# A change to a kernel

A Trainium2 kernel in Tile. Each change is traced through the code before it is run; then its result is given, and at the end why.

## The inputs

From the reference program:

~~~python
kernel_name = 'mk_gnn_ffn_d2_gnn_r16_5cc8e7'
~~~

The reference program's inputs, by name, type and shape:

~~~text
x: float32 [6250, 256]
src: int32 [100000]
dst: int32 [100000]
edge_type_8: int32 [100000]
edge_weight: float32 [100000]
L0_gnn_W: float32 [256, 256]
L0_gnn_b: float32 [256]
L0_gnn_W1: float32 [256, 256]
L0_gnn_b1: float32 [256]
L0_gnn_W2: float32 [256, 256]
L0_gnn_b2: float32 [256]
L0_ffn_router_w: float32 [8, 256]
L0_ffn_w1: float32 [8, 256, 256]
L0_ffn_b1: float32 [8, 256]
L0_ffn_w2: float32 [8, 256, 256]
L0_ffn_b2: float32 [8, 256]
L1_gnn_weight: float32 [8, 256, 256]
L1_gnn_h_bias: float32 [256]
L1_gnn_loop_weight: float32 [256, 256]
L1_ffn_router_w1: float32 [256, 128]
L1_ffn_router_b1: float32 [128]
L1_ffn_router_w2: float32 [128, 6]
L1_ffn_router_b2: float32 [6]
L1_ffn_expert_w1: float32 [6, 256, 256]
L1_ffn_expert_b1: float32 [6, 256]
L1_ffn_expert_w2: float32 [6, 256, 256]
L1_ffn_expert_b2: float32 [6, 256]
L1_ffn_expert_w3: float32 [6, 256, 256]
L1_ffn_expert_b3: float32 [6, 256]
~~~

## The kernel

This version passes the check below. Parts that the changes do not touch are left out, as marked.

~~~python
import math
from contextlib import ExitStack
import concourse.bass as bass
import concourse.tile as tile
from concourse import mybir
from concourse._compat import with_exitstack
# ... lines 7 to 24 stand in the diff
@with_exitstack
def gnn_ffn_kernel(ctx: ExitStack, tc: tile.TileContext, a, out):
# ... lines 27 to 33 stand in the diff
    def psum_mm(name):
        return p_mm.tile([128, 512], F32, tag="mm", name=name)
    def psum_sm(name):
        return p_sm.tile([128, 512], F32, tag="sm", name=name)
    ed = ctx.enter_context(tc.tile_pool(name="ed", bufs=1))
# ... lines 39 to 61 stand in the diff
    nc.vector.tensor_scalar(ident, jp, 0.0, None, op0=OP.is_equal)
    before = const.tile([128, 128], F32, name="before")
    nc.vector.tensor_scalar(before, jp, 0.0, None, op0=OP.is_gt)
    ones = const.tile([128, 128], F32, name="ones")
    nc.vector.memset(ones, 1.0)
    lanes_i = const.tile([128, 128], I32, name="lanes_i")
    nc.gpsimd.iota(lanes_i, pattern=[[1, 128]], base=0, channel_multiplier=0)
    lanes = const.tile([128, 128], F32, name="lanes")
    nc.vector.tensor_copy(lanes, lanes_i)
    rev_i = const.tile([128, 1, 8], I32, name="rev_i")
# ... lines 72 to 81 stand in the diff
    for name in (
        "L0_gnn_b",
        "L0_gnn_b1",
        "L0_ffn_b1",
        "L1_ffn_router_b1",
        "L1_ffn_expert_b1",
        "L1_ffn_expert_b2",
    ):
        ap = a[name]
        k = math.prod(ap.shape) // 128
        v = ap.rearrange("e (k f) -> (e k) f", f=128) if len(ap.shape) == 2 else ap.rearrange("(k f) -> k f", f=128)
        nc.sync.dma_start(rows[n : n + k, :], v)
        col0[name] = n
        n += k
    cols = const.tile([128, 48], F32, name="cols")
    pr = psum_sm("p_rows")
    nc.tensor.transpose(pr[:, :48], rows, ident[:48, :48])
    nc.vector.tensor_copy(cols, pr[:, :48])
    def col(name, i=0):
        j = col0[name] + i
        return cols[:, j : j + 1]
    def load_w(pool, name, tag=None):
        w = pool.tile([128, 2, a[name].shape[1]], F32, name=f"w_{name}", tag=tag or f"w_{name}")
        nc.sync.dma_start(w, a[name].rearrange("(k p) f -> p k f", p=128))
        return w
    def load_row(name):
        n = a[name].shape[-1]
# ... lines 109 to 224 stand in the diff
        o = const.tile(shape, F32, name=f"{name}_o")
        nc.scalar.activation(h, v, AF.Sqrt)
        nc.vector.reciprocal(r, h)
        nc.vector.tensor_mul(h, r, r)
        nc.vector.tensor_mul(h, h, v)
        nc.vector.tensor_scalar(h, h, -0.5, 1.5, op0=OP.mult, op1=OP.add)
        nc.vector.tensor_mul(o, r, h)
        return o
    def ln_stats(s):
        mv = const.tile([128, NT, 2], F32, name=f"mv{s}")
        for t in range(NT):
            st = work.tile([128, 6], F32, name=f"st{s}_{t}", tag="st", bufs=3)
            nc.vector.bn_stats(st, X[:, t, :])
            nc.vector.bn_aggr(mv[:, t, :], st)
        ve = const.tile([128, NT], F32, name=f"ve{s}")
        nc.vector.tensor_scalar(ve, mv[:, :, 1], EPS, None, op0=OP.add)
        return mv, rsqrt(f"ln{s}", ve, [128, NT])
    def normed(s, t, stats):
        mv, rstd = stats
        xn = work.tile([128, D], F32, name=f"xn{s}_{t}", tag="xn", bufs=3)
        nc.vector.tensor_scalar(
            xn, X[:, t, :], mv[:, t, 0:1], rstd[:, t : t + 1], op0=OP.subtract, op1=OP.mult
        )
        return xn
    def transpose_to(name, dest, x, bias=None):
        pt = p_tr.tile([128, 2, 128], F32, tag="tr", name=f"pt_{name}")
        for k in range(2):
            nc.tensor.transpose(pt[:, k, :], x[:, k * 128 : (k + 1) * 128], ident)
        if bias is None:
            nc.scalar.copy(dest, pt)
        else:
            for k in range(2):
                nc.scalar.activation(dest[:, k, :], pt[:, k, :], AF.Identity, bias=bias[k])
    def dense_T(name, w, xT, ncols, func, bias, dest):
        for f in range(2):
            ps = psum_mm(f"ph_{name}_{f}")
            for k in range(2):
                nc.tensor.matmul(
                    ps[:, :ncols],
                    w[:, k, f * 128 : (f + 1) * 128],
                    xT[:, k, :ncols],
                    start=(k == 0),
# ... lines 267 to 322 stand in the diff
    b2 = load_row("L0_gnn_b2")
    for g, n in GROUPS:
        hT = mlp.tile([128, 2, 512], F32, name=f"h7T{g}", tag="actT")
        for t in range(g, g + n):
            h7 = work.tile([128, D], F32, name=f"h7_{t}", tag="xn", bufs=3)
            nc.vector.tensor_scalar(h7, acc[:, t * D : (t + 1) * D], dinv[:, t : t + 1], None, op0=OP.mult)
            j = (t - g) * 128
            transpose_to(f"h7_{t}", hT[:, :, j : j + 128], h7, [col("L0_gnn_b", 0), col("L0_gnn_b", 1)])
        uT = mlp.tile([128, 2, 512], F32, name=f"uT{g}", tag="hid")
        dense_T(f"g1_{g}", w1, hT, n * 128, AF.Relu, [col("L0_gnn_b1", f) for f in range(2)], uT)
        for t in range(g, g + n):
            j = (t - g) * 128
            ps = psum_mm(f"pg2_{t}")
            for k in range(2):
                nc.tensor.matmul(ps[:, :D], uT[:, k, j : j + 128], w2[:, k, :], start=(k == 0), stop=False)
            nc.tensor.matmul(ps[:, :D], ones[0:1, :], b2, start=False, stop=True)
            nc.vector.tensor_add(X[:, t, :], X[:, t, :], ps[:, :D])
    graph0.close()
    def top(s, pool, p, n_e, pm, oh):
        key = pool.tile([128, NT, 8], F32, name=f"key{s}", tag="rt_k", bufs=1)[:, :, :n_e]
        km = pool.tile([128, NT], F32, name=f"km{s}", tag="rt_m", bufs=1)
        nc.vector.tensor_reduce(pm, p, axis=AX.X, op=OP.max)
        nc.vector.tensor_tensor(key, p, pm[:, :, None].to_broadcast([128, NT, n_e]), OP.is_equal)
        nc.vector.tensor_tensor(key, key, rev[:, :, :n_e].to_broadcast([128, NT, n_e]), OP.mult)
        nc.vector.tensor_reduce(km, key, axis=AX.X, op=OP.max)
        nc.vector.tensor_tensor(oh, key, km[:, :, None].to_broadcast([128, NT, n_e]), OP.is_equal)
    def route(s, pool, L, n_e, again):
        shape = [128, NT, n_e]
        def wide(x):
            return x[:, :, None].to_broadcast(shape)
        def small(name):
            return pool.tile([128, NT], F32, name=f"{name}{s}", tag=f"rt_{name}", bufs=1)
        oh1 = pool.tile([128, NT, 8], F32, name=f"oh1_{s}", tag="rt_o1", bufs=1)[:, :, :n_e]
        oh2 = pool.tile([128, NT, 8], F32, name=f"oh2_{s}", tag="rt_o2", bufs=1)[:, :, :n_e]
        C = pool.tile([128, NT, 8], F32, name=f"C{s}", bufs=1)[:, :, :n_e]
        mx, pm1, pm2, r, wa, wb = (small(x) for x in ("mx", "pm1", "pm2", "r", "wa", "wb"))
        nc.vector.tensor_reduce(mx, L, axis=AX.X, op=OP.max)
        nc.vector.tensor_tensor(L, L, wide(mx), OP.subtract)
        nc.scalar.activation(L, L, AF.Exp)
        nc.vector.tensor_reduce(mx, L, axis=AX.X, op=OP.add)
        nc.vector.reciprocal(r, mx)
        nc.vector.tensor_tensor(L, L, wide(r), OP.mult)
        top(f"{s}a", pool, L, n_e, pm1, oh1)
        nc.vector.scalar_tensor_tensor(L, oh1, -2.0, L, op0=OP.mult, op1=OP.add)
        top(f"{s}b", pool, L, n_e, pm2, oh2)
        if again:
            nc.vector.tensor_sub(r, pm2, pm1)
            nc.scalar.activation(wb, r, AF.Exp)
            nc.vector.tensor_scalar(r, wb, 1.0, None, op0=OP.add)
# ... lines 372 to 379 left out
        nc.vector.tensor_tensor(oh1, oh1, wide(wa), OP.mult)
        nc.vector.tensor_tensor(oh2, oh2, wide(wb), OP.mult)
        nc.vector.tensor_add(C, oh1, oh2)
        return C
    def mix_biases(s, C, n_e, b):
        for t in range(NT):
            pc = psum_sm(f"pc{s}_{t}")
            nc.tensor.transpose(pc[:n_e, :128], C[:, t, :], ident)
            cT = work.tile([8, 128], F32, name=f"cT{s}_{t}", tag="cT")
            nc.scalar.copy(cT[:n_e], pc[:n_e, :128])
            ps = psum_mm(f"pcb{s}_{t}")
            nc.tensor.matmul(ps[:, :D], cT[:n_e], b, start=True, stop=True)
            nc.vector.tensor_add(X[:, t, :], X[:, t, :], ps[:, :D])
    def mix(s, t, e, C, hT, j, w):
        ps = psum_mm(f"py{s}_{t}_{e}")
        for k in range(2):
            nc.tensor.matmul(ps[:, :D], hT[:, k, j : j + 128], w[:, k, :], start=(k == 0), stop=(k == 1))
        nc.vector.scalar_tensor_tensor(
            X[:, t, :], ps[:, :D], C[:, t, e : e + 1], X[:, t, :], op0=OP.mult, op1=OP.add
        )
    def load_experts(pool, name):
        n_e = a[name].shape[0]
        w = pool.tile([128, n_e, 2, D], F32, name=f"w_{name}")
# ... lines 403 to 405 left out
    graph1 = ctx.enter_context(ExitStack())
    g1p = graph1.enter_context(tc.tile_pool(name="graph1", bufs=1))
    ffn0 = ctx.enter_context(ExitStack())
    fp = ffn0.enter_context(tc.tile_pool(name="ffn0", bufs=1))
    fw1 = load_experts(fp, "L0_ffn_w1")
    fw2 = load_experts(fp, "L0_ffn_w2")
    wr = g1p.tile([128, 2, NR, D], F32, name="wr")
# ... lines 413 to 417 left out
    fb2 = fp.tile([8, D], F32, name="fb2")
    nc.sync.dma_start(fb2, a["L0_ffn_b2"])
    rw = fp.tile([8, D], F32, name="rw")
    nc.sync.dma_start(rw, a["L0_ffn_router_w"])
    rwT = fp.tile([128, 2, 8], F32, name="rwT")
    prw = psum_sm("prw")
    for k in range(2):
        nc.tensor.transpose(prw[:, k * 8 : (k + 1) * 8], rw[:, k * 128 : (k + 1) * 128], ident[:8, :8])
    nc.vector.tensor_copy(rwT.rearrange("p k e -> p (k e)"), prw[:, :16])
    st1 = ln_stats(1)
    XT = big.tile([128, 2, NP], F32, tag="big", name="XT1")
    L = fp.tile([128, NT, 8], F32, name="L1")
    for t in range(NT):
        xn = normed(1, t, st1)
        tok = slice(t * 128, (t + 1) * 128)
        transpose_to(f"x1_{t}", XT[:, :, tok], xn)
        nc.vector.tensor_add(X[:, t, :], X[:, t, :], xn)
        pl = psum_sm(f"pl1_{t}")
        for k in range(2):
            nc.tensor.matmul(pl[:, :8], XT[:, k, tok], rwT[:, k, :], start=(k == 0), stop=(k == 1))
        nc.vector.tensor_copy(L[:, t, :], pl[:, :8])
    C = route(0, fp, L, 8, False)
    mix_biases(0, C, 8, fb2)
    for g, n in GROUPS:
        for e in range(8):
            hT = fp.tile([128, 2, 512], F32, name=f"fh{g}_{e}", tag="hid", bufs=2)
            dense_T(
                f"f1_{g}_{e}",
                fw1[:, e],
                XT[:, :, g * 128 : (g + n) * 128],
                n * 128,
                AF.Gelu,
                [col("L0_ffn_b1", 2 * e + f) for f in range(2)],
                hT,
            )
# ... lines 453 to 459 stand in the diff
    hx_rows = hx.rearrange("(n r) d -> n (r d)", r=NR)
    st2 = ln_stats(2)
    acc = big.tile([128, (NT + 1) * D], F32, tag="big", name="acc1")
    nc.vector.memset(acc[:, NT * D :], 0.0)
    hp = graph1.enter_context(tc.tile_pool(name="hx", bufs=2))
    for t in range(NT):
        xn = normed(2, t, st2)
        xT = work.tile([128, 2, 128], F32, name=f"xT2_{t}", tag="xT")
        transpose_to(f"x2_{t}", xT, xn)
        h = hp.tile([128, NR * D], F32, name=f"hx{t}", tag="hx")
        for i in range(NR // 2):
            ps = psum_mm(f"phx{t}_{i}")
            for k in range(2):
                nc.tensor.matmul(
                    ps,
                    xT[:, k, :],
                    wr[:, k, 2 * i : 2 * i + 2, :].rearrange("p r o -> p (r o)"),
                    start=(k == 0),
                    stop=(k == 1),
                )
            if i % 2:
                nc.vector.tensor_copy(h[:, i * 512 : (i + 1) * 512], ps)
            else:
                nc.scalar.copy(h[:, i * 512 : (i + 1) * 512], ps)
        nc.sync.dma_start(hx_rows[t * 128 : (t + 1) * 128, :], h)
        ps = psum_mm(f"plo{t}")
        for k in range(2):
            nc.tensor.matmul(ps[:, :D], xT[:, k, :], wl[:, k, :], start=(k == 0), stop=(k == 1))
        nc.scalar.copy(acc[:, t * D : (t + 1) * D], ps[:, :D])
    graph1.close()
    vp = ctx.enter_context(tc.tile_pool(name="ffn1", bufs=1))
    vw1 = load_experts(vp, "L1_ffn_expert_w1")
# ... lines 492 to 498 stand in the diff
        )
        nc.vector.tensor_add(X[:, t, :], X[:, t, :], hb)
    va = ctx.enter_context(tc.tile_pool(name="ffn1_act", bufs=2))
    vb3 = va.tile([6, D], F32, name="vb3", bufs=1)
    nc.sync.dma_start(vb3, a["L1_ffn_expert_b3"])
    qw1 = load_w(va, "L1_ffn_router_w1")
    qw2 = const.tile([128, 6], F32, name="qw2")
    nc.sync.dma_start(qw2, a["L1_ffn_router_w2"])
    qb2 = load_row("L1_ffn_router_b2")
    st3 = ln_stats(3)
    XT = big.tile([128, 2, NP], F32, tag="big", name="XT3")
    L = va.tile([128, NT, 6], F32, name="L3", bufs=1)
    for g, n in GROUPS:
        for t in range(g, g + n):
            xn = normed(3, t, st3)
            transpose_to(f"x3_{t}", XT[:, :, t * 128 : (t + 1) * 128], xn)
        ps = psum_mm(f"pq{g}")
        for k in range(2):
            nc.tensor.matmul(
                ps[:, : n * 128],
# ... lines 519 to 524 left out
        nc.scalar.activation(q[:, : n * 128], ps[:, : n * 128], AF.Relu, bias=col("L1_ffn_router_b1"))
        for t in range(g, g + n):
            j = (t - g) * 128
            pl = psum_sm(f"pl3_{t}")
            nc.tensor.matmul(pl[:, :6], q[:, j : j + 128], qw2, start=True, stop=False)
            nc.tensor.matmul(pl[:, :6], ones[0:1, :], qb2, start=False, stop=True)
# ... lines 531 to 533 left out
    for g, n in GROUPS:
        m = n * 128
        for e in range(6):
            h1 = va.tile([128, 2, 512], F32, name=f"v1_{g}_{e}", tag="actT", bufs=2)
            h2 = va.tile([128, 2, 512], F32, name=f"v2_{g}_{e}", tag="hid", bufs=2)
            b1 = [col("L1_ffn_expert_b1", 2 * e + f) for f in range(2)]
            b2 = [col("L1_ffn_expert_b2", 2 * e + f) for f in range(2)]
            dense_T(f"e1_{g}_{e}", vw1[:, e], XT[:, :, g * 128 : (g + n) * 128], m, AF.Relu, b1, h1)
            dense_T(f"e2_{g}_{e}", vw2[:, e], h1, m, AF.Relu, b2, h2)
            for t in range(g, g + n):
                mix(1, t, e, C, h2, (t - g) * 128, vw3[:, e])
        for t in range(g, g + n):
            r = last if t == NT - 1 else 128
            nc.sync.dma_start(out[t * 128 : t * 128 + r, :], X[:r, t, :])
_INS = [
    "x",
    "src",
    "dst",
    "edge_type_8",
# ... lines 553 to 578 left out
def kernel(**inputs):
# ... lines 580 to 586 left out
    for name in _INS:
        v = _np.ascontiguousarray(inputs[name])
        arrays[f"in_{name}"] = v
        args[name] = nc.dram_tensor(
            f"in_{name}", v.shape, _mybir.dt.from_np(v.dtype), kind="ExternalInput"
        ).ap()
    out = nc.dram_tensor("out_0", (N, D), F32, kind="ExternalOutput").ap()
# ... lines 594 to 597 left out
~~~

## The check

Each version is built for the chip and then run in the instruction-level simulator with its race detector on. The run must end, and the outputs must be finite and agree with the reference within bounds. A version can fail by a data race, a semaphore race, a deadlock, NaN or inf, wrong values, a read of memory that it has not written, or a refusal by the build. The simulator fills memory that was never written with NaN and refuses most reads of bytes that still belong to an earlier tile. Tile gives a tile its slot at its first write; tiles of one tag take their slots in the order in which the code first writes them, while other ready work may be reordered; a deadlock over slots is found when the kernel is built. The race detector takes semaphore waits and drains, with what follows from them, as order. Queue order serves between TensorE's matmuls and transposes, except in the row-tile case below; on another engine it does not order a compute instruction's write after an earlier compute instruction's read, whatever the distance. It also counts as data races, when nothing orders them, two engines on one PSUM bank and 32-partition quadrant, reads included; two matmuls from different row tiles of one tiling mode into one bank and quadrant; and two Pool instructions in which different Q7 cores both read or both write the same 16 partitions, the cores being counted from each operand's start partition. A wait on an engine's compute instruction covers its earlier compute instructions. Most reads of SBUF or PSUM bytes last written under another tensor's name are refused, padding included.

## Change 1, to the kernel above

~~~diff
--- before.py
+++ after.py
@@ -7,18 +7,26 @@
 F32 = mybir.dt.float32
 I32 = mybir.dt.int32
 U8 = mybir.dt.uint8
+U16 = mybir.dt.uint16
+BF16 = mybir.dt.bfloat16
+F16 = mybir.dt.float16
 AF = mybir.ActivationFunctionType
 OP = mybir.AluOpType
 AX = mybir.AxisListType
-DVE = mybir.EngineType.DVE
+ENG = mybir.EngineType
 N = 6250
 D = 256
 E = 100000
 NT = 49
 NP = NT * 128
 EP, EC = 125, 800
-T = (E + NT * 127) // 128
+C_ = (E + 127) // 128
+T = C_ + NT - 1
 TL = (T + 7) // 8 * 8
+Q = (T + 127) // 128
+TH = TL // 2
+RW = 260
+DCH = 26
 NR = 8
 EPS = 1e-5
 GROUPS = [(g, min(4, NT - g)) for g in range(0, NT, 4)]
@@ -27,7 +35,6 @@
     nc = tc.nc
     const = ctx.enter_context(tc.tile_pool(name="const", bufs=1))
     dram = ctx.enter_context(tc.tile_pool(name="dram", bufs=1, space=bass.MemoryType.DRAM))
-    big = ctx.enter_context(tc.tile_pool(name="big", bufs=1))
     p_tr = ctx.enter_context(tc.tile_pool(name="p_tr", bufs=2, space=bass.MemoryType.PSUM))
     p_mm = ctx.enter_context(tc.tile_pool(name="p_mm", bufs=4, space=bass.MemoryType.PSUM))
     p_sm = ctx.enter_context(tc.tile_pool(name="p_sm", bufs=2, space=bass.MemoryType.PSUM))
@@ -39,23 +46,20 @@
     work = ctx.enter_context(tc.tile_pool(name="work", bufs=2))
     graph0 = ctx.enter_context(ExitStack())
     g0p = graph0.enter_context(tc.tile_pool(name="graph0", bufs=1))
-    sorting = ctx.enter_context(ExitStack())
-    sp = sorting.enter_context(tc.tile_pool(name="sort", bufs=1))
+    loading = ctx.enter_context(ExitStack())
+    sp = loading.enter_context(tc.tile_pool(name="edges", bufs=1, side="right"))
     def load_edges(name, dt):
         t = sp.tile([EP, EC], dt, name=f"e_{name}")
         nc.sync.dma_start(t, a[name].rearrange("(p c) -> p c", p=EP))
         return t
+    dst = load_edges("dst", I32)
+    dnext = sp.tile([EP, 1], I32, name="dnext")
+    nc.vector.memset(dnext, NP + 128)
+    nc.sync.dma_start(dnext[: EP - 1], a["dst"].rearrange("(p c) -> p c", p=EP)[1:EP, 0:1])
     src = load_edges("src", I32)
+    et = load_edges("edge_type_8", I32)
     ew = load_edges("edge_weight", F32)
-    dst = load_edges("dst", I32)
-    et = load_edges("edge_type_8", I32)
-    X = const.tile([128, NT, D], F32, name="X")
-    nc.vector.memset(X[:, NT - 1, :], 0.0)
-    xv = a["x"][0 : (NT - 1) * 128, :].rearrange("(t p) d -> p t d", p=128)
-    for t0 in range(0, NT - 1, 12):
-        nc.sync.dma_start(X[:, t0 : t0 + 12, :], xv[:, t0 : t0 + 12, :])
     last = N - (NT - 1) * 128
-    nc.sync.dma_start(X[:last, NT - 1, :], a["x"][(NT - 1) * 128 :, :])
     jp = const.tile([128, 128], I32, name="jp")
     nc.gpsimd.iota(jp, pattern=[[1, 128]], base=0, channel_multiplier=-1)
     ident = const.tile([128, 128], F32, name="ident")
@@ -72,10 +76,12 @@
     nc.gpsimd.iota(rev_i, pattern=[[0, 1], [-1, 8]], base=8, channel_multiplier=0)
     rev = const.tile([128, 1, 8], F32, name="rev")
     nc.vector.tensor_copy(rev, rev_i)
-    tidx_i = sp.tile([NT, TL], I32, name="tidx_i", tag="past")
-    nc.gpsimd.iota(tidx_i, pattern=[[1, TL]], base=0, channel_multiplier=0)
-    tidx = sp.tile([NT, TL], F32, name="tidx")
-    nc.vector.tensor_copy(tidx, tidx_i)
+    nextup = const.tile([128, 128], F32, name="nextup")
+    nc.vector.scalar_tensor_tensor(nextup, jp, -1.0, ident, op0=OP.is_equal, op1=OP.subtract)
+    part_i = const.tile([128, 1], I32, name="part_i")
+    nc.gpsimd.iota(part_i, pattern=[[0, 1]], base=0, channel_multiplier=1)
+    part = const.tile([128, 1], F32, name="part")
+    nc.vector.tensor_copy(part, part_i)
     rows = const.tile([48, 128], F32, name="rows")
     nc.vector.memset(rows, 0.0)
     col0, n = {}, 0
@@ -109,116 +115,176 @@
         r = const.tile([1, n], F32, name=f"r_{name}")
         nc.sync.dma_start(r, a[name].rearrange("(o n) -> o n", o=1))
         return r
-    def sort_edges(s, pool, keep, key, fields):
-        R = len(fields) + 1
-        held = pool if s == 0 else ed
-        hi_i = pool.tile([EP, EC], I32, name=f"hi_i{s}", tag="hi_i")
-        nc.vector.tensor_scalar(hi_i, key, 7, None, op0=OP.arith_shift_right)
-        hi = pool.tile([EP, EC], F32, name=f"hi{s}", tag="hi")
-        nc.vector.tensor_copy(hi, hi_i)
-        lo_i = pool.tile([EP, EC], I32, name=f"lo_i{s}", tag="lo_i")
-        nc.vector.tensor_scalar(lo_i, key, 127, None, op0=OP.bitwise_and)
-        rec = held.tile([EP, EC, R], I32, name=f"rec{s}")
-        nc.vector.tensor_copy(rec.bitcast(F32)[:, :, R - 1], lo_i)
-        for i, write in enumerate(fields):
-            write(rec[:, :, i])
-        eq = big.tile([EP, NT, EC], U8, name=f"eq{s}", tag="big")
-        cnt = pool.tile([EP, NT], F32, name=f"cnt{s}", tag="cnt")
-        for b in range(NT):
-            nc.vector.tensor_scalar(
-                eq[:, b, :], hi, float(b), None, op0=OP.is_equal, op1=OP.add, accum_out=cnt[:, b : b + 1]
-            )
-        ptot = psum_sm(f"ptot{s}")
-        nc.tensor.matmul(ptot[:, :NT], ones[:EP, :], cnt, start=True, stop=True)
-        ppre = psum_sm(f"ppre{s}")
-        nc.tensor.matmul(ppre[:EP, :NT], before[:EP, :EP], cnt, start=True, stop=True)
-        tot = pool.tile([128, NT], I32, name=f"tot{s}", tag="tot")
-        nc.vector.tensor_scalar(tot, ptot[:, :NT], 127.0, None, op0=OP.add)
-        til_i = pool.tile([128, NT], I32, name=f"til_i{s}", tag="til_i")
-        nc.vector.tensor_scalar(til_i, tot, 7, None, op0=OP.arith_shift_right)
-        til = pool.tile([128, NT], F32, name=f"til{s}", tag="til")
-        nc.vector.tensor_copy(til, til_i)
-        end = pool.tile([128, NT], F32, name=f"end{s}", tag="end")
-        nc.vector.tensor_tensor_scan(end, ones[:, :NT], til, 0.0, op0=OP.mult, op1=OP.add)
-        base = pool.tile([128, NT], F32, name=f"base{s}", tag="base")
-        nc.vector.tensor_sub(base, end, til)
-        nc.vector.tensor_scalar(base, base, 128.0, -1.0, op0=OP.mult, op1=OP.add)
-        nc.vector.tensor_add(base[:EP], base[:EP], ppre[:EP, :NT])
-        pos = pool.tile([EP, EC], F32, name=f"pos{s}", tag="lo_i")
-        nc.vector.memset(pos, 0.0)
-        one = ones[:EP, 0:1].to_broadcast([EP, EC])
-        for b in range(NT):
-            run = pool.tile([EP, EC], F32, name=f"run{s}_{b}", tag="run")
-            nc.vector.tensor_tensor_scan(run, one, eq[:, b, :], base[:EP, b : b + 1], op0=OP.mult, op1=OP.add)
-            nc.vector.copy_predicated(pos, eq[:, b, :], run)
-        pos_i = pool.tile([EP, EC], I32, name=f"pos_i{s}", tag="hi_i")
-        nc.vector.tensor_copy(pos_i, pos)
-        lane_i = pool.tile([EP, EC], I32, name=f"lane_i{s}", tag="run")
-        nc.vector.tensor_scalar(lane_i, pos_i, 127, None, op0=OP.bitwise_and)
-        nc.vector.tensor_scalar(pos_i, pos_i, 7, None, op0=OP.arith_shift_right)
-        at = held.tile([EP, EC], I32, name=f"at{s}")
-        nc.vector.scalar_tensor_tensor(at, lane_i, float(TL), pos_i, op0=OP.mult, op1=OP.add)
-        pend = psum_sm(f"pend{s}")
-        nc.tensor.transpose(pend[:NT, :128], end, ident)
-        endc = pool.tile([NT, 1], F32, name=f"endc{s}", tag="endc")
-        nc.vector.tensor_copy(endc, pend[:NT, 0:1])
-        past = pool.tile([NT, TL], F32, name=f"past{s}", tag="past")
-        nc.vector.tensor_scalar(past, tidx, endc, None, op0=OP.is_ge)
-        blk = keep.tile([1, TL], I32, name=f"blk{s}")
-        h = TL // 2
-        for i in range(2):
-            pb = psum_sm(f"pblk{s}_{i}")
-            nc.tensor.matmul(pb[:1, :h], ones[:NT, 0:1], past[:, i * h : (i + 1) * h], start=True, stop=True)
-            nc.vector.tensor_copy(blk[:, i * h : (i + 1) * h], pb[:1, :h])
-        table = dram.tile([128 * TL, R], I32, name=f"sorted{s}")
-        back = keep.tile([128, TL, R], I32, name=f"back{s}")
-        nc.vector.memset(back, 0)
-        nc.vector.memset(back.bitcast(F32)[:, :, R - 1], -1.0)
-        nc.sync.dma_start(table.rearrange("(p t) r -> p t r", p=128), back)
-        def scatter():
+    table = dram.tile([C_, 128 * 4], I32, name="edge_table")
+    records = table.rearrange("c (e r) -> (c e) r", r=4)
+    rec = sp.tile([EP, EC, 4], I32, name="rec")
+    recf = rec.bitcast(F32)
+    hi_i = sp.tile([EP, EC], I32, name="hi_i")
+    nc.vector.tensor_scalar(hi_i, dst, 7, None, op0=OP.arith_shift_right)
+    hi = sp.tile([EP, EC], BF16, name="hi")
+    nc.vector.tensor_copy(hi, hi_i)
+    eqd = sp.tile([EP, EC], BF16, name="eqd")
+    cntd = sp.tile([EP, NT], F32, name="cntd")
+    for b in range(NT):
+        nc.vector.tensor_scalar(
+            eqd, hi, float(b), None, op0=OP.is_equal, op1=OP.add, accum_out=cntd[:, b : b + 1]
+        )
+    nc.gpsimd.tensor_copy(rec[:, :, 0], dst)
+    nc.gpsimd.tensor_copy(rec[:, :, 1], src)
+    nc.gpsimd.tensor_copy(recf[:, :, 2], ew)
+    nc.vector.scalar_tensor_tensor(rec[:, :, 3], src, float(NR), et, op0=OP.mult, op1=OP.add)
+    nc.sync.dma_start(records[:E].rearrange("(p c) r -> p (c r)", p=EP), rec)
+    pad = sp.tile([C_ * 128 - E, 4], I32, name="pad")
+    nc.vector.memset(pad, 0)
+    nc.vector.memset(pad[:, 0:1], NP + 128)
+    nc.sync.dma_start(records[E:], pad)
+    falls = sp.tile([EP, 2], F32, name="falls")
+    fall = sp.tile([EP, EC], BF16, name="fall")
+    nc.vector.tensor_tensor(fall[:, : EC - 1], hi[:, 1:], hi[:, : EC - 1], OP.is_lt)
+    nc.vector.tensor_reduce(falls[:, 0:1], fall[:, : EC - 1], axis=AX.X, op=OP.max)
+    nhi_i = sp.tile([EP, 1], I32, name="nhi_i")
+    nc.vector.tensor_scalar(nhi_i, dnext, 7, None, op0=OP.arith_shift_right)
+    nhi = sp.tile([EP, 1], BF16, name="nhi")
+    nc.vector.tensor_copy(nhi, nhi_i)
+    nc.vector.tensor_tensor(falls[:, 1:2], nhi, hi[:, EC - 1 :], OP.is_lt)
+    pfall = psum_sm("pfall")
+    nc.tensor.matmul(pfall[:1, :2], ones[:EP, 0:1], falls, start=True, stop=True)
+    nfall = sp.tile([1, 1], F32, name="nfall")
+    nc.vector.tensor_reduce(nfall, pfall[:1, :2], axis=AX.X, op=OP.max)
+    nfall_i = sp.tile([1, 1], I32, name="nfall_i")
+    nc.vector.tensor_copy(nfall_i, nfall)
+    unsorted = nc.values_load(
+        nfall_i[0:1, 0:1], min_val=0, max_val=EP, skip_runtime_bounds_check_because="it is a count"
+    )
+    with tc.If(unsorted > 0):
+        with tc.tile_pool(name="reorder", bufs=1) as rp:
+            ptot = psum_sm("ptotd")
+            nc.tensor.matmul(ptot[:EP, :NT], ones[:EP, :EP], cntd, start=True, stop=True)
+            ppre = psum_sm("ppred")
+            nc.tensor.matmul(ppre[:EP, :NT], before[:EP, :EP], cntd, start=True, stop=True)
+            tot = rp.tile([EP, NT], F32, name="totd")
+            nc.vector.tensor_copy(tot, ptot[:EP, :NT])
+            base = rp.tile([EP, NT], F32, name="based")
+            nc.vector.tensor_tensor_scan(base, ones[:EP, :NT], tot, -1.0, op0=OP.mult, op1=OP.add)
+            nc.vector.tensor_sub(base, base, tot)
+            nc.vector.tensor_add(base, base, ppre[:EP, :NT])
+            pos = rp.tile([EP, EC], F32, name="posd")
+            one = ones[:EP, 0:1].to_broadcast([EP, EC])
+            eq = rp.tile([EP, EC], BF16, name="eqd2")
+            run = rp.tile([EP, EC], F32, name="rund")
+            for b in range(NT):
+                nc.vector.tensor_scalar(eq, hi, float(b), None, op0=OP.is_equal)
+                nc.vector.tensor_tensor_scan(run, one, eq, base[:, b : b + 1], op0=OP.mult, op1=OP.add)
+                nc.vector.copy_predicated(pos, eq.bitcast(U16), run)
+            pos_i = rp.tile([EP, EC], I32, name="posd_i")
+            nc.vector.tensor_copy(pos_i, pos)
             for c in range(EC):
                 ins = nc.gpsimd.indirect_dma_start(
-                    out=table,
-                    out_offset=bass.IndirectOffsetOnAxis(ap=at[:, c : c + 1], axis=0),
+                    out=records,
+                    out_offset=bass.IndirectOffsetOnAxis(ap=pos_i[:, c : c + 1], axis=0),
                     in_=rec[:, c, :],
                     in_offset=None,
                 )
-                tc.declare_no_dep(ins.ins, group=f"scatter{s}", reason="every edge has a place of its own")
-                tc.add_to_no_dep_group(f"scatter{s}", ins.ins)
-        def load_sorted():
-            nc.gpsimd.dma_start(back, table.rearrange("(p t) r -> p t r", p=128))
-        return hi, rec, blk, back, scatter, load_sorted
-    def aggregate(s, pool, acc, table, back, blk, weighted):
-        R = 3 if weighted else 2
-        backf = back.bitcast(F32)
-        blocks = []
-        for t in range(T):
-            if t % 8 == 0:
-                _, blocks = nc.values_load_multi_w_load_instructions(
-                    blk[0:1, t : t + 8],
-                    engines=[DVE],
-                    min_val=0,
-                    max_val=NT,
-                    skip_runtime_bounds_check_because="it counts blocks that ended, of which there are NT",
-                )
-            g = pool.tile([128, D], F32, name=f"g{s}_{t}", tag="g", bufs=12)
-            last = nc.gpsimd.indirect_dma_start(
-                out=g,
-                out_offset=None,
-                in_=table,
-                in_offset=bass.IndirectOffsetOnAxis(ap=back[:, t, 0:1], axis=0),
-            )
-            m = pool.tile([128, 128], F32, name=f"m{s}_{t}", tag="m", bufs=4)
-            lane = backf[:, t, R - 1 : R]
-            if weighted:
-                nc.vector.tensor_scalar(m, lanes, lane, backf[:, t, 1:2], op0=OP.is_equal, op1=OP.mult)
-            else:
-                nc.vector.tensor_scalar(m, lanes, lane, None, op0=OP.is_equal)
-            ps = psum_mm(f"pa{s}_{t}")
-            nc.tensor.matmul(ps[:, :D], m, g, start=True, stop=True)
-            here = acc[:, bass.ds(blocks[t % 8] * D, D)]
-            nc.vector.tensor_add(here, here, ps[:, :D])
-        return last
+                tc.declare_no_dep(ins.ins, group="reorder", reason="every edge has a place of its own")
+                tc.add_to_no_dep_group("reorder", ins.ins)
+    def tile_list(s, pool, tot):
+        def col1(name, dt=F32):
+            return pool.tile([NT, 1], dt, name=f"{name}{s}", tag=f"tl_{name}")
+        pe0 = psum_sm(f"pe0_{s}")
+        nc.tensor.matmul(pe0[:NT, 0:1], before[:NT, :NT], tot, start=True, stop=True)
+        e0_i, e1_i = col1("e0", I32), col1("e1", I32)
+        nc.vector.tensor_copy(e0_i, pe0[:NT, 0:1])
+        nc.vector.tensor_scalar(e1_i, pe0[:NT, 0:1], tot, 127.0, op0=OP.add, op1=OP.add)
+        nc.vector.tensor_scalar(e0_i, e0_i, 7, None, op0=OP.arith_shift_right)
+        nc.vector.tensor_scalar(e1_i, e1_i, 7, None, op0=OP.arith_shift_right)
+        f, nt = col1("f"), col1("nt")
+        nc.vector.tensor_copy(f, e0_i)
+        nc.vector.tensor_sub(nt, e1_i, e0_i)
+        some = col1("some")
+        nc.vector.tensor_scalar(some, tot, 0.0, None, op0=OP.is_gt)
+        nc.vector.tensor_mul(nt, nt, some)
+        pt0 = psum_sm(f"pt0_{s}")
+        nc.tensor.matmul(pt0[:NT, 0:1], before[:NT, :NT], nt, start=True, stop=True)
+        tend, ahead = col1("tend"), col1("ahead")
+        nc.vector.tensor_add(tend, pt0[:NT, 0:1], nt)
+        nc.vector.tensor_sub(ahead, f, pt0[:NT, 0:1])
+        psh = psum_sm(f"psh_{s}")
+        nc.tensor.matmul(psh[:NT, 0:1], nextup[:NT, :NT], ahead, start=True, stop=True)
+        steps = pool.tile([NT, 2], F32, name=f"steps{s}", tag="tl_steps")
+        nc.vector.memset(steps, 1.0)
+        nc.vector.tensor_copy(steps[:, 1:2], psh[:NT, 0:1])
+        past = pool.tile([NT, Q * 128], F32, name=f"past{s}", tag="tl_past")
+        nc.vector.tensor_scalar(past, turn[:NT, :], tend, None, op0=OP.is_ge)
+        return steps, past
+    turn_i = sp.tile([128, Q * 128], I32, name="turn_i")
+    nc.gpsimd.iota(turn_i, pattern=[[1, Q * 128]], base=0, channel_multiplier=0)
+    turn = g0p.tile([128, Q * 128], F32, name="turn")
+    nc.vector.tensor_copy(turn, turn_i)
+    pcd = psum_sm("pcd")
+    nc.tensor.matmul(pcd[:NT, 0:1], cntd, ones[:EP, 0:1], start=True, stop=True)
+    totd = sp.tile([NT, 1], F32, name="totd1")
+    nc.vector.tensor_copy(totd, pcd[:NT, 0:1])
+    steps, past = tile_list("d", g0p, totd)
+    blkd = ed.tile([1, TL], I32, name="blkd")
+    for h in range(2):
+        pb = psum_sm(f"pblkd{h}")
+        nc.tensor.matmul(pb[:1, :TH], steps[:, 0:1], past[:, h * TH : (h + 1) * TH], start=True, stop=True)
+        nc.vector.tensor_copy(blkd[:, h * TH : (h + 1) * TH], pb[:1, :TH])
+    pq = psum_sm("pq")
+    for q in range(Q):
+        nc.tensor.matmul(
+            pq[:, 2 * q : 2 * q + 2], past[:, q * 128 : (q + 1) * 128], steps, start=True, stop=True
+        )
+    pqv = pq[:, : 2 * Q].rearrange("p (q k) -> p q k", k=2)
+    turnq_i = sp.tile([128, Q], I32, name="turnq_i")
+    nc.gpsimd.iota(turnq_i, pattern=[[128, Q]], base=0, channel_multiplier=1)
+    natq = sp.tile([128, Q], F32, name="natq")
+    nc.vector.tensor_add(natq, pqv[:, :, 1], turnq_i)
+    natq_i = sp.tile([128, Q], I32, name="natq_i")
+    nc.vector.tensor_scalar(natq_i, natq, float(C_ - 1), None, op0=OP.min)
+    first = sp.tile([128, Q], F32, name="first")
+    nc.vector.tensor_scalar(first, pqv[:, :, 0], 128.0, None, op0=OP.mult)
+    M = sp.tile([128, Q, 128, 4], I32, name="M")
+    for q in range(Q):
+        nc.gpsimd.indirect_dma_start(
+            out=M[:, q].rearrange("p e r -> p (e r)"),
+            out_offset=None,
+            in_=table,
+            in_offset=bass.IndirectOffsetOnAxis(ap=natq_i[:, q : q + 1], axis=0),
+        )
+    dloc = sp.tile([128, Q, 128], F32, name="dloc")
+    srcm = sp.tile([128, Q, 128], F32, name="srcm")
+    idxf = sp.tile([128, Q, 128], F32, name="idxf")
+    ewm = sp.tile([128, Q, 128], F32, name="ewm")
+    mine = sp.tile([128, Q, 128], F32, name="mine")
+    for q in range(Q):
+        nc.vector.tensor_scalar(dloc[:, q], M[:, q, :, 0], first[:, q : q + 1], None, op0=OP.subtract)
+    nc.vector.tensor_scalar(mine, dloc, 0.0, None, op0=OP.is_ge)
+    nc.vector.scalar_tensor_tensor(mine, dloc, 128.0, mine, op0=OP.is_lt, op1=OP.mult)
+    nc.vector.scalar_tensor_tensor(dloc, dloc, 1.0, mine, op0=OP.add, op1=OP.mult)
+    nc.vector.tensor_scalar(dloc, dloc, -1.0, None, op0=OP.add)
+    nc.vector.scalar_tensor_tensor(srcm, M[:, :, :, 1], 1.0, mine, op0=OP.add, op1=OP.mult)
+    nc.vector.tensor_scalar(srcm, srcm, -1.0, None, op0=OP.add)
+    nc.gpsimd.tensor_copy(idxf, M[:, :, :, 3])
+    nc.gpsimd.tensor_copy(ewm, M.bitcast(F32)[:, :, :, 2])
+    dlocb = sp.tile([128, Q, 128], BF16, name="dlocb")
+    nc.vector.tensor_copy(dlocb, dloc)
+    lane_rows = dram.tile([Q * 128, 128], BF16, name="lane_rows")
+    nc.sync.dma_start(lane_rows.rearrange("(q p) e -> p q e", p=128), dlocb)
+    def to_edges(name, pool, rows, dt):
+        t = pool.tile([128, Q * 128], dt, name=name)
+        for q0 in range(0, Q, 4):
+            n = min(4, Q - q0)
+            pt = psum_mm(f"p_{name}{q0}")
+            for q in range(n):
+                nc.tensor.transpose(pt[:, q * 128 : (q + 1) * 128], rows[:, q0 + q], ident)
+            nc.scalar.copy(t[:, q0 * 128 : (q0 + n) * 128], pt[:, : n * 128])
+        return t
+    srcT = to_edges("srcT", g0p, srcm, F32)
+    ewT = to_edges("ewT", g0p, ewm, F32)
+    dlocT = to_edges("dlocT", ed, dloc, F32)
+    idxT = to_edges("idxT", ed, idxf, I32)
+    loading.close()
     def rsqrt(name, v, shape):
         r = work.tile(shape, F32, name=f"{name}_r", tag="rs_r", bufs=1)
         h = work.tile(shape, F32, name=f"{name}_h", tag="rs_h", bufs=1)
@@ -267,56 +333,234 @@
                     stop=(k == 1),
                 )
             nc.scalar.activation(dest[:, f, :ncols], ps[:, :ncols], func, bias=bias[f])
-    def copied(f):
-        return lambda o: nc.vector.tensor_copy(o.bitcast(f.dtype), f)
-    def table_row(o):
-        nc.vector.scalar_tensor_tensor(o, src, float(NR), et, op0=OP.mult, op1=OP.add)
-    hi0, rec0, blk0, back0, scatter0, load0 = sort_edges(0, sp, g0p, src, [copied(dst), copied(ew)])
-    rec0f = rec0.bitcast(F32)
-    scatter0()
+    keys = ctx.enter_context(ExitStack())
+    kp = keys.enter_context(tc.tile_pool(name="keys", bufs=1, side="right"))
+    srcT_i = kp.tile([128, TL], I32, name="srcT_i", tag="t1")
+    nc.vector.tensor_copy(srcT_i, srcT[:, :TL])
+    key_i = kp.tile([128, TL], I32, name="key_i", tag="t2")
+    nc.vector.tensor_scalar(key_i, srcT_i, 7, None, op0=OP.arith_shift_right)
+    hib = kp.tile([128, TL], BF16, name="hib")
+    nc.vector.tensor_copy(hib, key_i)
+    nc.vector.tensor_scalar(key_i, srcT_i, 127, None, op0=OP.bitwise_and)
+    lob = kp.tile([128, TL], BF16, name="lob")
+    nc.vector.tensor_copy(lob, key_i)
+    eq = kp.tile([128, NT, TL], BF16, name="eq")
+    for b in range(NT):
+        nc.vector.tensor_scalar(eq[:, b, :], hib, float(b), None, op0=OP.is_equal)
+    sel = kp.tile([128, 2 * NT - 1], BF16, name="sel")
+    nc.vector.memset(sel, 0.0)
+    nc.vector.memset(sel[:, NT - 1 : NT], 1.0)
+    pcnt = [psum_mm(f"pcnt{h}") for h in range(2)]
+    for b in range(NT):
+        for h in range(2):
+            nc.tensor.matmul(
+                pcnt[h][:NT, :TH],
+                sel[:, NT - 1 - b : 2 * NT - 1 - b],
+                eq[:, b, h * TH : (h + 1) * TH],
+                start=(b == 0),
+                stop=(b == NT - 1),
+            )
+    cnts = kp.tile([NT, TL], F32, name="cnts", tag="t1")
+    for h in range(2):
+        nc.scalar.copy(cnts[:, h * TH : (h + 1) * TH], pcnt[h][:NT, :TH])
+    base = kp.tile([NT, TL], F32, name="base", tag="t3")
+    one = ones[:NT, 0:1].to_broadcast([NT, TL])
+    nc.vector.tensor_tensor_scan(base, one, cnts, 0.0, op0=OP.mult, op1=OP.add)
+    tots = kp.tile([NT, 1], F32, name="tots")
+    nc.vector.tensor_copy(tots, base[:, TL - 1 :])
+    pst = psum_sm("pst")
+    nc.tensor.matmul(pst[:NT, 0:1], before[:NT, :NT], tots, start=True, stop=True)
+    start0 = kp.tile([NT, 1], F32, name="start0")
+    nc.vector.tensor_copy(start0, pst[:NT, 0:1])
+    base_i = kp.tile([NT, TL], I32, name="base_i", tag="t2")
+    nc.vector.scalar_tensor_tensor(base_i, base, start0, cnts, op0=OP.add, op1=OP.subtract)
+    qr = kp.tile([64 + NT, TL], F16, name="qr")
+    nc.vector.memset(qr, 0.0)
+    half_i = kp.tile([NT, TL], I32, name="half_i", tag="t4")
+    nc.vector.tensor_scalar(half_i, base_i, 10, None, op0=OP.arith_shift_right)
+    nc.vector.tensor_copy(qr[:NT], half_i)
+    nc.vector.tensor_scalar(base_i, base_i, 1023, None, op0=OP.bitwise_and)
+    nc.vector.tensor_copy(qr[64:], base_i)
+    selq = kp.tile([64 + NT, NT], F16, name="selq")
+    nc.vector.memset(selq, 0.0)
+    nc.vector.tensor_scalar(selq[:NT], ident[:NT, :NT], 1024.0, None, op0=OP.mult)
+    nc.vector.tensor_copy(selq[64:], ident[:NT, :NT])
+    beforeb = kp.tile([128, 128], BF16, name="beforeb")
+    nc.vector.tensor_copy(beforeb, before)
+    pos = kp.tile([128, TL], F32, name="pos", tag="t3")
+    nc.vector.memset(pos, float(2 * E))
+    for b in range(NT):
+        for h in range(2):
+            cs = slice(h * TH, (h + 1) * TH)
+            pp = psum_mm(f"ppos{b}_{h}")
+            nc.tensor.matmul(pp[:, :TH], beforeb, eq[:, b, cs], start=True, stop=False)
+            nc.tensor.matmul(pp[:, :TH], selq[:, b : b + 1].to_broadcast([64 + NT, 128]), qr[:, cs], start=False, stop=True)
+            nc.vector.copy_predicated(pos[:, cs], eq[:, b, cs].bitcast(U16), pp[:, :TH])
+    at = g0p.tile([128, TL], I32, name="at")
+    nc.vector.tensor_copy(at, pos)
+    steps, past = tile_list("s", g0p, tots)
+    blks = g0p.tile([1, TL], I32, name="blks")
+    nats = g0p.tile([1, TL], I32, name="nats")
+    firsts = g0p.tile([128, TL], F32, name="firsts")
+    first_of = g0p.tile([NT, 128], F32, name="first_of")
+    nc.vector.memset(first_of, 128.0)
+    for h in range(2):
+        cs = slice(h * TH, (h + 1) * TH)
+        pb = psum_sm(f"pblks{h}")
+        nc.tensor.matmul(pb[:1, :TH], steps[:, 0:1], past[:, cs], start=True, stop=True)
+        nc.vector.tensor_copy(blks[:, cs], pb[:1, :TH])
+        pn = psum_sm(f"pnats{h}")
+        nc.tensor.matmul(pn[:1, :TH], steps[:, 1:2], past[:, cs], start=True, stop=True)
+        nat = kp.tile([1, TH], F32, name=f"nat{h}", tag="nat")
+        nc.vector.tensor_add(nat, pn[:1, :TH], turn[:1, cs])
+        nc.vector.tensor_scalar(nats[:, cs], nat, float(C_ - 1), None, op0=OP.min)
+        pf = psum_sm(f"pfirsts{h}")
+        nc.tensor.matmul(pf[:, :TH], first_of, past[:, cs], start=True, stop=True)
+        nc.scalar.copy(firsts[:, cs], pf[:, :TH])
+    parts = kp.tile([128, 3, TL], BF16, name="parts")
+    rest = kp.tile([128, TL], F32, name="rest", tag="t1")
+    nc.vector.tensor_copy(parts[:, 0], ewT[:, :TL])
+    nc.vector.tensor_sub(rest, ewT[:, :TL], parts[:, 0])
+    nc.vector.tensor_copy(parts[:, 1], rest)
+    nc.vector.tensor_sub(rest, rest, parts[:, 1])
+    nc.vector.tensor_copy(parts[:, 2], rest)
+    lanes_b = kp.tile([128, 128, DCH], BF16, name="lanes_b")
+    nc.vector.tensor_copy(lanes_b, lanes[:, :, None].to_broadcast([128, 128, DCH]))
     pdeg = psum_sm("pdeg")
-    for c in range(EC):
-        ml = work.tile([EP, 128], F32, name=f"ml{c}", tag="ml", bufs=3)
-        nc.vector.tensor_scalar(
-            ml, lanes[:EP], rec0f[:, c, 2:3], rec0f[:, c, 1:2], op0=OP.is_equal, op1=OP.mult
-        )
-        mh = work.tile([EP, NT], F32, name=f"mh{c}", tag="mh", bufs=3)
-        nc.vector.tensor_scalar(mh, lanes[:EP, :NT], hi0[:, c : c + 1], None, op0=OP.is_equal)
-        nc.tensor.matmul(pdeg[:, :NT], ml, mh, start=(c == 0), stop=(c == EC - 1))
+    for c0 in range(0, TL, DCH):
+        cs = slice(c0, c0 + DCH)
+        ohl = kp.tile([128, 128, DCH], BF16, name=f"ohl{c0}", tag="ohl", bufs=2)
+        nc.vector.tensor_tensor(ohl, lob[:, None, cs].to_broadcast([128, 128, DCH]), lanes_b, OP.is_equal)
+        we = kp.tile([128, 3, NT, DCH], BF16, name=f"we{c0}", tag="we", bufs=2)
+        for j in range(3):
+            nc.vector.tensor_tensor(
+                we[:, j], parts[:, j, None, cs].to_broadcast([128, NT, DCH]), eq[:, :, cs], OP.mult
+            )
+        for c in range(DCH):
+            nc.tensor.matmul(
+                pdeg[:, : 3 * NT],
+                ohl[:, :, c],
+                we.rearrange("p j b c -> p (j b) c")[:, :, c],
+                start=(c0 + c == 0),
+                stop=(c0 + c == TL - 1),
+            )
     deg = const.tile([128, NT], F32, name="deg")
-    nc.vector.tensor_scalar(deg, pdeg[:, :NT], 1.0, None, op0=OP.add)
+    degs = const.tile([128, 3 * NT], F32, name="degs")
+    nc.vector.tensor_copy(degs, pdeg[:, : 3 * NT])
+    nc.vector.tensor_add(deg, degs[:, 2 * NT :], degs[:, NT : 2 * NT])
+    nc.vector.tensor_add(deg, deg, degs[:, :NT])
+    nc.vector.tensor_scalar(deg, deg, 1.0, None, op0=OP.add)
     some = const.tile([128, NT], F32, name="some")
     nc.vector.tensor_scalar(some, deg, 0.0, None, op0=OP.is_gt)
     nc.vector.tensor_scalar(deg, deg, 1e-30, None, op0=OP.max)
     dinv = rsqrt("deg", deg, [128, NT])
     nc.vector.tensor_mul(dinv, dinv, some)
-    _, _, blk1, back1, scatter1, load1 = sort_edges(1, sp, ed, dst, [table_row])
+    keys.close()
+    big = ctx.enter_context(tc.tile_pool(name="big", bufs=1, side="right"))
+    X = big.tile([128, NT, D], F32, name="X")
+    nc.vector.memset(X[:, NT - 1, :], 0.0)
+    xv = a["x"][0 : (NT - 1) * 128, :].rearrange("(t p) d -> p t d", p=128)
+    for t0 in range(0, NT - 1, 12):
+        nc.sync.dma_start(X[:, t0 : t0 + 12, :], xv[:, t0 : t0 + 12, :])
+    nc.sync.dma_start(X[:last, NT - 1, :], a["x"][(NT - 1) * 128 :, :])
     st0 = ln_stats(0)
     acc = big.tile([128, (NT + 1) * D], F32, tag="big", name="acc0")
     nc.vector.memset(acc[:, NT * D :], 0.0)
     w = load_w(g0p, "L0_gnn_W")
-    xw = dram.tile([NP, D], F32, name="xw")
-    for g, n in GROUPS:
-        for t in range(g, g + n):
-            xn = normed(0, t, st0)
-            xT = work.tile([128, 2, 128], F32, name=f"xT0_{t}", tag="xT")
-            transpose_to(f"x0_{t}", xT, xn)
-            ps = psum_mm(f"pxw{t}")
-            for k in range(2):
-                nc.tensor.matmul(ps[:, :D], xT[:, k, :], w[:, k, :], start=(k == 0), stop=(k == 1))
-            nc.scalar.activation(
-                acc[:, t * D : (t + 1) * D], ps[:, :D], AF.Copy, scale=dinv[:, t : t + 1]
+    for t in range(NT):
+        xn = normed(0, t, st0)
+        xT = work.tile([128, 2, 128], F32, name=f"xT0_{t}", tag="xT")
+        transpose_to(f"x0_{t}", xT, xn)
+        ps = psum_mm(f"pxw{t}")
+        for k in range(2):
+            nc.tensor.matmul(ps[:, :D], xT[:, k, :], w[:, k, :], start=(k == 0), stop=(k == 1))
+        nc.scalar.activation(acc[:, t * D : (t + 1) * D], ps[:, :D], AF.Copy, scale=dinv[:, t : t + 1])
+    def blocks_of(blk, t0, engines, top):
+        _, v = nc.values_load_multi_w_load_instructions(
+            blk[0:1, t0 : t0 + 8],
+            engines=engines,
+            min_val=0,
+            max_val=top,
+            skip_runtime_bounds_check_because="it is counted or bounded",
+        )
+        return v
+    msgs = dram.tile([C_ * 128, RW], F32, name="msgs")
+    with tc.tile_pool(name="expand", bufs=3) as xp:
+        tailm = xp.tile([C_ * 128 - E, RW], F32, name="tailm", bufs=1)
+        nc.vector.memset(tailm, 0.0)
+        nc.vector.memset(tailm[:, D : D + 1], float(NP + 128))
+        nc.sync.dma_start(msgs[E:], tailm)
+        for t0 in range(0, TL, 8):
+            blocks = blocks_of(blkd, t0, [ENG.PE], NT)
+            n = min(8, T - t0)
+            rows = xp.tile([128, 8, 128], BF16, name=f"rows{t0}", tag="rows")
+            nc.sync.dma_start(
+                rows,
+                lane_rows[t0 : t0 + 8, :].rearrange("(o t) e -> o t e", o=1).to_broadcast([128, 8, 128]),
             )
-        nc.sync.dma_start(
-            xw[g * 128 : (g + n) * 128, :].rearrange("(t p) d -> p t d", p=128),
-            acc[:, g * D : (g + n) * D].rearrange("p (t d) -> p t d", d=D),
-        )
-    load0()
-    sorting.close()
-    with tc.tile_pool(name="gather0", bufs=1) as gp:
-        last_gather = aggregate(0, gp, acc, xw, back0, blk0, True)
-    with tc.issue_after(last_gather.ins):
-        scatter1()
+            sT = xp.tile([128, 8, 128], F32, name=f"sT{t0}", tag="sT")
+            nc.vector.tensor_scalar(sT, rows, part, None, op0=OP.is_equal)
+            msg = xp.tile([128, 8, RW], F32, name=f"msg{t0}", tag="msg")
+            nc.vector.tensor_copy(msg[:, :, D], srcT[:, t0 : t0 + 8])
+            for j in range(n):
+                ps = psum_mm(f"px{t0 + j}")
+                nc.tensor.matmul(
+                    ps[:, :D], sT[:, j, :], acc[:, bass.ds(blocks[j] * D, D)], start=True, stop=True
+                )
+                nc.scalar.activation(
+                    msg[:, j, :D], ps[:, :D], AF.Copy, scale=ewT[:, t0 + j : t0 + j + 1]
+                )
+                ins = nc.gpsimd.indirect_dma_start(
+                    out=msgs,
+                    out_offset=bass.IndirectOffsetOnAxis(ap=at[:, t0 + j : t0 + j + 1], axis=0),
+                    in_=msg[:, j, :],
+                    in_offset=None,
+                    bounds_check=C_ * 128 - 1,
+                    oob_is_err=False,
+                )
+                tc.declare_no_dep(ins.ins, group="messages", reason="every edge has a place of its own")
+                tc.add_to_no_dep_group("messages", ins.ins)
+    with tc.tile_pool(name="sum", bufs=3) as mp:
+        for t0 in range(0, TL, 8):
+            n = min(8, T - t0)
+            blocks = blocks_of(blks, t0, [ENG.DVE], NT)
+            tiles = blocks_of(nats, t0, [ENG.SP, ENG.Activation], C_ - 1)
+            g = mp.tile([128, 8, RW], F32, name=f"g0_{t0}", tag="g")
+            for j in range(n):
+                eng = nc.sync if j % 2 else nc.scalar
+                eng.dma_start(g[:, j, :], msgs[bass.ds(tiles[j] * 128, 128), :])
+            key = mp.tile([128, 8], F32, name=f"key{t0}", tag="key")
+            nc.vector.tensor_sub(key[:, :n], g[:, :n, D], firsts[:, t0 : t0 + n])
+            m = mp.tile([128, 8, 128], F32, name=f"m0_{t0}", tag="m")
+            for j in range(n):
+                nc.gpsimd.tensor_scalar(m[:, j], lanes, key[:, j : j + 1], None, op0=OP.is_equal)
+                ps = psum_mm(f"pa0_{t0 + j}")
+                nc.tensor.matmul(ps[:, :D], m[:, j, :], g[:, j, :D], start=True, stop=True)
+                here = acc[:, bass.ds(blocks[j] * D, D)]
+                nc.vector.tensor_add(here, here, ps[:, :D])
+    def aggregate(pool, acc, table):
+        for t0 in range(0, TL, 8):
+            n = min(8, T - t0)
+            blocks = blocks_of(blkd, t0, [ENG.DVE], NT)
+            m = pool.tile([128, 8, 128], F32, name=f"m1_{t0}", tag="m", bufs=3)
+            nc.vector.tensor_tensor(
+                m[:, :n],
+                lanes[:, None, :].to_broadcast([128, n, 128]),
+                dlocT[:, t0 : t0 + n, None].to_broadcast([128, n, 128]),
+                OP.is_equal,
+            )
+            for j in range(n):
+                g = pool.tile([128, D], F32, name=f"g1_{t0 + j}", tag="g", bufs=12)
+                nc.gpsimd.indirect_dma_start(
+                    out=g,
+                    out_offset=None,
+                    in_=table,
+                    in_offset=bass.IndirectOffsetOnAxis(ap=idxT[:, t0 + j : t0 + j + 1], axis=0),
+                )
+                ps = psum_mm(f"pa1_{t0 + j}")
+                nc.tensor.matmul(ps[:, :D], m[:, j, :], g, start=True, stop=True)
+                here = acc[:, bass.ds(blocks[j] * D, D)]
+                nc.vector.tensor_add(here, here, ps[:, :D])
     mlp = graph0.enter_context(tc.tile_pool(name="mlp", bufs=2))
     w1 = load_w(mlp, "L0_gnn_W1")
     w2 = load_w(mlp, "L0_gnn_W2")
@@ -453,7 +697,6 @@
             for t in range(g, g + n):
                 mix(0, t, e, C, hT, (t - g) * 128, fw2[:, e])
     ffn0.close()
-    load1()
     hb = const.tile([128, D], F32, name="hb")
     nc.sync.dma_start(hb, a["L1_gnn_h_bias"].rearrange("(o d) -> o d", o=1).to_broadcast([128, D]))
     hx = dram.tile([NP * NR, D], F32, name="hx")
@@ -492,7 +735,7 @@
     vw2 = load_experts(vp, "L1_ffn_expert_w2")
     vw3 = load_experts(vp, "L1_ffn_expert_w3")
     with tc.tile_pool(name="gather1", bufs=1) as gp:
-        aggregate(1, gp, acc, hx, back1, blk1, False)
+        aggregate(gp, acc, hx)
     for t in range(NT):
         nc.vector.scalar_tensor_tensor(
             X[:, t, :], acc[:, t * D : (t + 1) * D], math.sqrt(0.5), X[:, t, :], op0=OP.mult, op1=OP.add
~~~

### Trace

1. Hunks in order.
- Constants: `C_` = 100127//128 = 782, `T` = 830, `TL` = 832, `Q` = 957//128 = 7, `TH` = 416, `RW` = 260, `DCH` = 26 (832 = 32·26). `C_*128 - E` = 96.
- `big` moves later, to the right side.
- Pool `edges` replaces `sort`; new `dnext`; `X` loads move.
- `nextup`, `part` replace `tidx`.
- `sort_edges` and the old `aggregate` go. New: DRAM `table`, the `tc.If` reorder, `tile_list`, gather `M`, `lane_rows`, `to_edges`.
- Pool `keys` (tags t1 to t4, `ohl`, `we`), positions `at`, degree in `pdeg`, `X`, DRAM `msgs`, pools `expand` and `sum`, new `aggregate`.
- `load1()` removed; the last `aggregate` call changes.

2. `dnext`: memset of all 125 partitions, then a DMA into 0..123 of `[1:EP, 0:1]`, one element per partition. Tile orders the two writes. The Trainium skill does not say whether a builder refuses a one-element last dim; left open.

3. `rec`: is every field written before the store? Fields 0, 1, 2 come from `nc.gpsimd.tensor_copy`, field 3 from VectorE. The Pool copies all start at partition 0, so each Q7 core keeps its 16 partitions. `records[:E]` and `records[E:]` together fill 100096 rows. Closed.

4. The branch. `nfall` sums over partitions the flags `hi[next] < hi[this]`, at most 125, matching `max_val=EP`. The input generator is left out, so both paths are traced. Inside, `pos` has no memset, but each `hi` lies in 0..48 (6249>>7 = 48), so `copy_predicated` writes every element once, and positions cover 0..E-1. `copy_predicated` may count `pos` as read before its first write; the Trainium skill does not say. This is possible only on the taken path. `ptot`, `ppre` take the two `sm` slots; `pfall` has already been read into `nfall`.

5. `tile_list`. `steps[:,1]` = `ahead[m+1] - ahead[m]`: `nextup[p,j]` is 1 at p = j+1 and -1 at p = j, and `ahead[0]` = 0. For turn t in block b the sum over finished blocks telescopes to `ahead[b]`, so `nat` = t + f[b] - pt0[b]. An empty block has `tend` equal to its predecessor's, and telescopes too. After the last block the sum adds `-ahead[48]`, giving nat = t, clamped to 781, with block 49, the zero block of `acc`. The turn count is at most 782 + 48 = 830 = T. `past` is 896 wide; the reads reach 832 and 896. The second call reuses tags `tl_*` in `g0p` with one slot; the first call's readers (`pblkd`, `pq`) come earlier in the code, so no cycle.

6. `pq`: seven single matmuls with `start=True` into columns 2q of one bank. Each clears bits and overwrites its own columns; data elsewhere stays, and nothing accumulates. Fine.

7. `M` gather: rows 0..781 of `table`, all written. `dloc` = dst − 128·block, masked to −1 outside 0..127. Pad rows carry 6400; in block 48 that gives 256, masked; in block 49 it gives 128, and `is_lt 128` masks it. Real rows in block 49 are negative. `idxf` at most 50,007 before clamping by data (6249·8+7 = 49,999), below `hx` rows 50,176; pads give 0.

8. Space in `edges`, per partition: four edge tiles 12.8 K, `rec` 12.8 K, `hi_i` 3.2, `hi`/`eqd`/`fall` 4.8, `turn_i` 3.5, `M` 14.3, five 3.5 K tiles 17.9, `dlocb` 1.8: about 72 KB, small. In `keys`: `eq` 49·832·2 = 81,536; t1..t4 13,312; `hib`, `lob`, `qr` 4,992; `parts` 4,992; `lanes_b` 6,656; `ohl` 13,312; `we` 2·7,644; about 142 KB. Beside it `g0p` holds turn, past, srcT, ewT (14.3 K), at, blks, nats, firsts (13.3 K), w 2 K; `ed` 10.5 K; `work` near 7 K; `const` near 11 K. The total is about 202 KB = 198 KiB against about 208 KiB. With `big`: 50,176 + 51,200 = 101 KB, plus 60 KB, plus `expand` 3·(2,048+4,096+8,320)+1,040 = 44 KB: 206 KB = 201 KiB, which fits. `sum`: 3·(8,320+4,096) = 37 KB, fits. `mlp` is 16 K plus weights.

9. Tag sharing in `keys`, one slot each. t1: `srcT_i` read into `key_i` twice, then `cnts`, read up to `base_i`, then `rest`. t2: `key_i` read into `lob`, then `base_i`. t3: `base` read by `base_i`, then `pos`. Each successor writes its own bytes before a read; `rest` is fully written by `tensor_sub`. No cycle.

10. Keys. `srcm` = −1 gives `hib` = −1, which matches no block, so `pos` keeps 200,000 and `bounds_check` 100,095 drops it. `qr` halves: up to 97 and 1023, exact in fp16; 1024 is exact too. `qr[64:]` starts at partition 64 with 49 partitions, single input from partition 0, a quadrant start. `selq[:, b:b+1].to_broadcast` is a stationary operand with step 0; legality is not given by the Trainium skill. Both matmuls of `pp` span more than 64 rows, so one row tile. `copy_predicated` has only one SBUF-and-PSUM mix, `pos` and mask both at partition 0.

11. Degree: 832 matmuls of 147 columns in one group, three bf16 parts of the weight, products with 0/1 exact. Masked edges have `eq` = 0. Columns 830 and 831 come from the 896-wide transposes, so they are written.

12. `expand`. `msg` is `[128, 8, 260]`. Writers: `tensor_copy(msg[:, :, D], ...)` writes column 256; `activation(msg[:, j, :D], ...)` writes columns 0..255. Reader: the scatter with `in_=msg[:, j, :]`, columns 0..259. Who writes columns 257, 258, 259? No line does: there is no memset of `msg`, unlike `tailm`, which has `memset(tailm, 0.0)` over all 260. On the first trip (t0 = 0, j = 0) the DMA reads 12 bytes per partition never written under `msg0`. The pool opens after `keys.close()` and `loading.close()`, but those were right-side pools, so the bytes may be untouched or may belong to the closed `reorder` pool. From t0 = 24 on, the slot has held an earlier `msg` tile; those columns are still unwritten under the new name. The check fails most reads of memory that the kernel has not written, padding included. If untouched bytes only read as NaN, they travel to `msgs` and `g` columns 257..259, which no compute reads (`g[:, j, :D]`, `g[:, :n, D]`), and reach no output. The read itself remains on every schedule.

13. Remaining places. `acc[:, bass.ds(blocks[j]*D, D)]` on TensorE stays below (49+1)·256. `msgs` rows 0..E−1 are all scattered, the tail is stored; `g` loads read at most row 100,095. `sum` writes `acc` only after the scatters, which follow the TensorE reads of `acc`. The key for the tail is 6400 − 128·48 = 256, or 128 in block 49, matching no lane. The Pool `tensor_scalar` has SBUF operands from partition 0. On the last trip n = 830 − 824 = 6, and all reads use `:n`.

14. Weighing. Build refusals (step 2, step 10, dynamic operands) are possible but rest on no printed rule. The indexing of steps 5 to 11 closes. The read of `msg[:, j, 257:260]` in step 12 is certain on every schedule and ranks first; the forecast is a refusal of that read as unwritten memory, with some chance that it is tolerated as unused NaN.

Verdict before the run: it reads memory that it has not written, or goes out of bounds (chance of passing: 27 in 100).

### Result

The version read memory that it had not written, or went out of bounds.

~~~text
RuntimeError: Attempt to read data for sbuf tensor msg0_5372 (id: 333) accessed memory that's potentially conflicting with
  - lob_2945 (line 345, id: 73)
~~~

## Trying a fix

Step 12 found this: the scatter reads columns 257 to 259 of `msg0`, which no line writes. The message's tensor `msg0_5372` is that tile; `lob_2945` (line 345, id 73), from the closed `keys` pool, last owned the bytes. One repair is to write those columns in every `msg` tile.

~~~diff
--- before.py
+++ after.py
@@ -502,4 +502,5 @@
             nc.vector.tensor_scalar(sT, rows, part, None, op0=OP.is_equal)
             msg = xp.tile([128, 8, RW], F32, name=f"msg{t0}", tag="msg")
+            nc.vector.memset(msg[:, :, D + 1 :], 0.0)
             nc.vector.tensor_copy(msg[:, :, D], srcT[:, t0 : t0 + 8])
             for j in range(n):
~~~

The memset writes columns 257 to 259, the copy column 256 and the activation columns 0 to 255, so each scattered row of 260 is whole under its own name. Tile orders the memset before the scatters; no space is added. The remaining risk is a fault hidden behind this one: the dynamic scatter into `msgs`, the `sum` loads, or the final numbers. The traced indexing closes, so passing is likelier. Chance of passing: 77 in 100.

The patched version passed the check.

The run confirms that the memset of columns 257 to 259 cures the fault for the check, and that no further fault was hidden behind it (the patched version was not run on a chip). It adds one VectorE memset per trip. No compute reads the columns it fills, so it changes no result. Narrowing the scatter and the rows of `msgs` to the 257 used columns would be another place to mend, not tried.

## Why change 1 failed

The deciding rule is the check's own: most reads of bytes last written under another tensor's name are refused, padding included. Before the change the scatter read `rec[:, c, :]`, whose R fields were all written: the last by the `lo_i` copy and the others by `fields`. Its rows had no padding columns.

By the code, a chip would not be harmed (not run): the stale bytes reach `msgs` and `g`, where compute reads only columns 0 to 256.

On a chip. Only the checker objects to this; by the code and the pages no harm to the result on a chip follows (not run).

The trace in hindsight. Step 12 decided it, with the right cause.

- Step 12 guessed the bytes "may be untouched or may belong to the closed `reorder` pool"; they belonged to `lob` of `keys`. That `keys` was a right-side pool did not rule it out, since a later pool on the other side can reach the bytes that a closed pool gave up.
- Step 7: "at most 50,007 before clamping" is false; nothing clamps, and the maximum is 6249·8+7 = 49,999.
- Step 13: "all reads use `:n`" is false; `blocks_of`, the `lane_rows` load and the `srcT` copy read `t0 : t0 + 8`, up to 832, all written.

The run settles the build doubts of steps 2 and 10 and shows that the pools of step 8 fit. The patched version keeps step 4's `copy_predicated` without a memset; whether that branch ran depends on left-out inputs.

To carry over. When a change pads a row (here `RW` = 260 for 257 used columns) and a DMA moves the whole row, list the columns each writer covers against the range the DMA reads. Unwritten padding may still hold a closed pool's tile, and the check refuses that read.
